# Expert-routed feed-forward block, rotary self-attention, second expert-routed feed-forward block

A Trainium2 kernel in raw Bass, and a series of changes to it. Each change is traced through the code, then its result is given.

The kernel runs `ffn(0)`, then attention over eight batches of 256 tokens, then `ffn(1)`, with one instruction queue per engine inside a single block. Attention is software-pipelined in turns `i` of sixteen steps `n`: the tensor engine computes scores, transposes and value products, the scalar engine exponentials, the vector engine row maxima and copies, and GpSimd the splitting of maxima into parts and the spreading of values. The sync queue moves tensors and transposes query and key rows by DMA. Buffers such as `vx`, `qkT` and `parts` have two halves chosen by batch parity, `probs` has eight head slots, and the PSUM banks are reused by name. Counting semaphores such as `pv_done`, `st_filled`, `s_reduced`, `m_split` and `qk_turned` order producers against their readers.

## The inputs

The reference program's inputs, by name, type and shape:

~~~text
L0_attn_x: float32 [8, 256, 128]
L0_attn_W_q: float32 [128, 128]
L0_attn_W_k: float32 [128, 128]
L0_attn_W_v: float32 [128, 128]
L0_attn_W_o: float32 [128, 128]
L0_ffn_gate_w: float32 [8, 128]
L0_ffn_shared_gate: float32 [256, 128]
L0_ffn_shared_up: float32 [256, 128]
L0_ffn_shared_down: float32 [128, 256]
L0_ffn_r_gate: float32 [8, 256, 128]
L0_ffn_r_up: float32 [8, 256, 128]
L0_ffn_r_down: float32 [8, 128, 256]
~~~

## The kernel

This version passes the check below. Parts that the changes do not touch are left out, as marked.

~~~python
from contextlib import ExitStack
import concourse.bass as bass
from concourse import mybir
from concourse.alu_op_type import AluOpType as ALU
import numpy as np
ACT = mybir.ActivationFunctionType
AX = mybir.AxisListType
F32 = mybir.dt.float32
BF16 = mybir.dt.bfloat16
I32 = mybir.dt.int32
U32 = mybir.dt.uint32
P = 128
D = 128
B, L = 8, 256
H, DH = 16, 8
F = 256
E = 8
N = B * L
TILES = N // P
CHUNK = 4
CHUNKS = TILES // CHUNK
SLOT_TILES = TILES + E - 1
FIRST = (4, 12)
STEP = [(slice(0, f), slice(f, TILES)) for f in FIRST]
BEFORE_RSTD = 3
HELD = 4
SURE = FIRST[1] - (E - 1)
LOADS = [(0, 2), (2, SURE), (SURE, 8), (8, 12), (12, 16), (16, 20), (20, SLOT_TILES)]
HOME = [f + E - 1 for f in FIRST]
PIECES = [(0, 2), (2, 4), (4, 8), (8, 12), (12, 14), (14, TILES)]
LOAD_OF = [k for k, (j0, j1) in enumerate(LOADS) for j in range(j0, j1)]
ROW = D + 1
EPS = 1e-5
KROWS = 64
MCOL = 6 * DH
QUADS = H // 4
def build(nc, x_in, wqkv_in, wo_in, wgate_in, shgu_in, shdn_in, rgu_in, rdn_in, tab_in, tabb_in, out):
    ctx = ExitStack()
    with ctx:
        def sb(name, shape, dt):
            return ctx.enter_context(nc.sbuf_tensor(name, shape, dt))
        def sem(name):
            return ctx.enter_context(nc.semaphore(name))
        def sems(name, n):
            return [sem(f"{name}{i}") for i in range(n)]
# ... lines 46 to 111 left out
        xs_dram = nc.dram_tensor("xs_sorted", (SLOT_TILES * P, ROW), F32, kind="Internal").ap()
        xs_slots = xs_dram.rearrange("(j p) d -> p j d", p=P)
        y_dram = nc.dram_tensor("y_by_token", (N + SLOT_TILES * P, D), F32, kind="Internal").ap()
# ... lines 115 to 134 left out
        bank = [ctx.enter_context(nc.psum_tensor(f"bank{i}", [P, 512], F32)) for i in range(8)]
# ... lines 136 to 140 left out
        def logits_of(n, b):
            s = STEP[n][b]
            return logits_bank[n][b][:, 0:(s.stop - s.start) * E]
        def turned_bank(n, c):
            return bank[2 * n + c % 2]
# ... lines 146 to 174 left out
            def __init__(self, eng, s):
                self.eng, self.s, self.n = eng, s, 0
            def note(self, ins):
                ins.then_inc(self.s, 1)
                self.n += 1
            def link(self, ins):
                ins.then_inc(self.s, 1)
                self.n += 1
                self.eng.wait_ge(self.s, self.n)
        HH = H // 2
        AHEAD = 5
        def part_at(u, t, q, rows):
            return parts[u][:, t, :, q, :, rows]
        def by_half(a_):
            return a_.rearrange("p (f h d) -> p f h d", f=2, d=DH)
        class Turn:
            def __init__(self, i):
                self.i, self.u, self.v = i, i % 2, 1 - i % 2
                has = lambda k: 0 <= i + k < B
                self.e, self.m, self.pr, self.nx, self.nx2, self.f = (has(k) for k in (0, 1, 2, 3, 4, -1))
            def unit(self, n):
                k = n + H - HH + AHEAD
                b, half, k = (self.i + k // H, k % H // HH, k % HH)
                return (b, half, k) if 0 <= b < B else None
            def early(self, late):
                c = self.i - late - (B - CHUNKS)
                return c if 0 <= c < CHUNKS - 1 else None
        def work_of(name):
            return work[uses.index(name) % 2]
        def st_bank(i, h):
            return (H * i + h) % 3
        def attention(turn):
            for i in range(-2, B + 1):
                turn(Turn(i))
        def routed(turn):
            for j in range(-1, SLOT_TILES + 1):
                turn(j, j % 2, lambda d, j=j: 0 <= j + d < SLOT_TILES)
        block = ctx.enter_context(nc.Block())
        @block.sync
        def _(sp):
            def turn_rows(b, half, t):
                u, s = b % 2, slice(t * P, (t + 1) * P)
                sp.wait_ge(part3, 2 * b + t + 1)
                if b >= 2:
                    sp.wait_ge(st_filled, H * (b - 2) + HH * (half + 1))
                sp.dma_start_transpose(
                    qkT[u][:, half, :, :, s].rearrange("p q r s -> p (q r) s"),
                    parts[u][:, t, half].rearrange("p q h c -> p (q h c)")).then_inc(qk_turned[half][u], 16)
            def attention_rows(batches):
                for b in batches:
                    for half in range(2):
                        for t in range(2):
                            turn_rows(b, half, t)
            xv = x_in.rearrange("p (c i d) -> c p i d", i=CHUNK, d=D)
            sp.dma_start(x[:, 0:CHUNK, :], xv[0]).then_inc(x_loaded[0], 16)
            sp.dma_start(tab[:], tab_in).then_inc(tab_loaded, 16)
            sp.dma_start(tabb[:], tabb_in).then_inc(tab_loaded, 16)
            sp.dma_start(wgate[:], wgate_in).then_inc(gate_loaded, 16)
            for c in range(1, CHUNKS):
                sp.dma_start(x[:, c * CHUNK:(c + 1) * CHUNK, :], xv[c]).then_inc(x_loaded[c], 16)
            sp.dma_start(shgu[:], shgu_in).then_inc(shw_loaded, 16)
            sp.dma_start(shdn[:], shdn_in).then_inc(shw_loaded, 16)
            sp.wait_ge(slots_set, 1)
            sp.dma_start(xs_slots, xg[:]).then_inc(slots_cleared, 16)
            sp.dma_start(rgu[:], rgu_in).then_inc(rw_loaded, 16)
            sp.dma_start(rdn[:], rdn_in).then_inc(rw_loaded, 16)
            sp.dma_start(wqkv[:], wqkv_in).then_inc(aw_loaded, 16)
            sp.dma_start(wo[:], wo_in).then_inc(aw_loaded, 16)
            for n in range(2):
                for k, (j0, j1) in enumerate(LOADS):
# ... lines 245 to 270 left out
        def _(pool):
# ... lines 272 to 274 left out
            g.memset(zero[:], 0.0).then_inc(consts_set, 1)
            pool.wait_ge(consts_set, 2)
            def ffn_rstd(n, c):
                pool.wait_ge(ln_stats, n * CHUNKS + c + 1)
                s = slice(c * CHUNK, (c + 1) * CHUNK)
                st.link(g.tensor_scalar_add(rstd[:, s], meanvar[:, s, 1], EPS))
                g.tensor_tensor(rstd[:, s], rstd[:, s], neghalf[:, s], ALU.pow).then_inc(ln_rstd, 1)
            def scatter(n, b, tiles):
                pool.wait_ge(slot_ready, 2 * n + b + 1)
                pool.wait_ge(slots_cleared, 16 * (n + 1))
                first = STEP[n][b].start
                done = sum(STEP[m][b].stop - STEP[m][b].start for m in range(n))
                for i in tiles:
                    pool.wait_ge(xs_ready[b], done + i - first + 1)
                    g.indirect_dma_start(
                        xs_dram, bass.IndirectOffsetOnAxis(ap=slot[:, i:i + 1], axis=0), xs[:, i, :], None,
                        bounds_check=SLOT_TILES * P - 1, oob_is_err=False).then_inc(scattered[b], 16)
            def scatter_results(n):
                for j in range(SLOT_TILES):
                    pool.wait_ge(xg_loaded[LOAD_OF[j]], 16 * (n + 1))
                    pool.wait_ge(ys_ready, n * SLOT_TILES + j + 1)
                    g.indirect_dma_start(
                        y_dram, bass.IndirectOffsetOnAxis(ap=xg[:, j, D:ROW].bitcast(U32), axis=0), ys[:, j, :], None,
                        bounds_check=N + SLOT_TILES * P - 1, oob_is_err=False).then_inc(y_scattered[int(j >= HOME[n])], 16)
                    if n == 0:
                        beside_routed(j)
# ... lines 301 to 305 left out
            scatter(0, 1, range(FIRST[0], TILES))
            pool.wait_ge(consts_set, 4)
            pool.wait_ge(buffers_cleared, 2)
            for u in range(2):
                v5 = vx[u][:].rearrange("p t (f s g) c -> p (t f) s g c", f=2, s=2)
# ... lines 311 to 314 left out
            def turn(T, piece=None):
                i, u, v = T.i, T.u, T.v
                def split_max(b, half):
                    w, h0 = b % 2, half * HH
                    pool.wait_ge(s_reduced, H * b + HH * half + HH)
                    m = negmax[:, w, :, h0:h0 + HH]
                    mc = [parts[w][:, :, half, 0, :, MCOL + k] for k in range(3)]
                    st.link(g.tensor_copy(mc[0], m))
                    st.link(g.tensor_tensor(mrem[:], m, mc[0], ALU.subtract))
                    st.link(g.tensor_copy(mc[1], mrem[:]))
                    g.tensor_tensor(mc[2], mrem[:], mc[1], ALU.subtract).then_inc(m_split, 1)
                def clear_max_parts():
                    pool.wait_ge(filled["mb"], i + 1)
                    for t in range(2):
                        g.memset(part_at(u, t, 0, slice(MCOL, MCOL + 3)), 0.0)
                def rotate(t):
                    pool.wait_ge(roped, 2 * (i + 2) + t + 1)
                    g.tensor_tensor(rot[:, t, :], rc[:, t, :], rs[:, t, :], ALU.add).then_inc(rotated, 1)
                def remainder(t):
                    pool.wait_ge(part1, 2 * (i + 2) + t + 1)
                    for q in range(2):
                        cols = slice(q * D, (q + 1) * D)
                        ins = g.tensor_tensor(by_half(rem[:, t, cols]), by_half(rot[:, t, cols]), part_at(u, t, q, slice(2 * DH, 3 * DH)), ALU.subtract)
                    ins.then_inc(rem_ready, 1)
                def third(t):
                    pool.wait_ge(part2, 2 * (i + 2) + t + 1)
                    for q, at in ((0, 3), (1, 0)):
                        ins = g.tensor_tensor(
                            part_at(u, t, q, slice(at * DH, (at + 1) * DH)), by_half(rem[:, t, q * D:(q + 1) * D]),
                            part_at(u, t, q, slice(5 * DH, 6 * DH)), ALU.subtract)
                    ins.then_inc(part3, 1)
                def values(t):
                    vs = vstage[:, v, t, :].rearrange("p (f s g d) -> p f s g d", f=2, s=2, g=4)
                    vd = vx[v][:, t].rearrange("p (f s g) c -> p f s g c", f=2, s=2)
                    for k in range(2):
                        ins = g.tensor_copy(vd[:, :, k, :, k * DH:(k + 1) * DH], vs[:, :, k])
                    if t == 1:
                        ins.then_inc(vx_ready, 1)
                def inverse_std():
                    pool.wait_ge(a_stats, i + 4)
                    st.link(g.tensor_scalar_add(rstd2[:, v, :], meanvar2[:, v, :, 1], EPS))
                    g.tensor_tensor(rstd2[:, v, :], rstd2[:, v, :], neghalf[:, 0:2], ALU.pow).then_inc(a_rstd, 1)
                def normalise_rows(t):
                    pool.wait_ge(a_rstd, i + 4)
                    g.tensor_scalar(xn2[:, v, t, :], x[:, 2 * (i + 3) + t, :], meanvar2[:, v, t, 0:1], rstd2[:, v, t:t + 1],
                                    ALU.subtract, ALU.mult).then_inc(a_xn, 1)
                def spread_values():
                    pool.wait_ge(emptied["qkv1"], i + 2)
                    if i >= 1:
                        pool.wait_ge(pv_done, 8 * i)
                    values(0)
                    values(1)
                if piece == "deviation":
                    inverse_std()
                    return
                if i == -2:
                    return
                if i == -1:
                    rotate(0)
                    rotate(1)
                    remainder(0)
                    remainder(1)
                    third(0)
                    third(1)
                    spread_values()
                    split_max(0, 0)
                    inverse_std()
                    normalise_rows(0)
                    normalise_rows(1)
                    return
                if T.e:
                    split_max(i, 1)
                if T.pr:
                    rotate(0)
                    rotate(1)
                    clear_max_parts()
                if T.nx:
                    inverse_std()
                if T.pr:
                    remainder(0)
                if T.nx:
                    normalise_rows(0)
                if T.pr:
                    remainder(1)
                if T.nx:
                    normalise_rows(1)
                if T.pr:
                    third(0)
                if T.m:
                    split_max(i + 1, 0)
                if T.pr:
                    third(1)
# ... lines 407 to 410 left out
            def beside_routed(j):
                if j == 13:
                    turn(Turn(-3), "deviation")
                if j == 15:
                    turn(Turn(-2), "deviation")
# ... lines 416 to 423 left out
        def _(act):
            a = nc.scalar
            def copy_chunk(n, c):
                act.wait_ge(xT_filled, n * CHUNKS + c + 1)
                a.copy(xnT[:, c * 512:(c + 1) * 512], turned_bank(n, c)[:]).then_inc(xT_copied, 1)
            def tanh(n, b):
                act.wait_ge(top_ready, 2 * n + b + 1)
                a.activation(tanh_half[:, STEP[n][b]], top[:, STEP[n][b]], ACT.Tanh, scale=0.5).then_inc(tanh_ready, 1)
            def scale(n, b, tiles):
                act.wait_ge(score_ready, 2 * n + b + 1)
                for i in tiles:
                    a.activation(xs[:, i, 0:D], xn[:, i, :], ACT.Copy, scale=score[:, i:i + 1]).then_inc(xs_ready[b], 1)
            def silu(n, c):
                act.wait_ge(sg_filled, n * CHUNKS + c + 1)
                if n * CHUNKS + c:
                    act.wait_ge(sh_ready, n * CHUNKS + c)
                for k in range(2):
                    ins = a.activation(sgate[:, k, :], gate_bank[k][:], ACT.Silu)
                    ins.then_inc(ssilu, 1)
            def ffn(n):
                if n == 0:
                    copy_chunk(n, 0)
                    copy_chunk(n, 1)
                    tanh(n, 0)
                    copy_chunk(n, 2)
                    copy_chunk(n, 3)
                    scale(n, 0, range(FIRST[0]))
                    tanh(n, 1)
                    silu(n, 0)
                    scale(n, 1, range(FIRST[0], 10))
                    silu(n, 1)
                    scale(n, 1, range(10, TILES))
                    silu(n, 2)
                else:
                    scale(n, 0, range(HELD, FIRST[1]))
                    silu(n, 1)
                    copy_chunk(n, CHUNKS - 1)
                    tanh(n, 1)
                    silu(n, 2)
                    scale(n, 1, range(FIRST[1], TILES))
                silu(n, 3)
                r = n * SLOT_TILES
                def copy_gT(j):
                    act.wait_ge(gT_filled, r + j + 1)
                    a.copy(xgT[:, j % 2, :], gT_bank[j % 2][:, 0:P]).then_inc(gT_copied, 1)
                def turn(j, u, has):
                    if has(1):
                        act.wait_ge(gu_filled, r + j + 2)
                        if r + j + 1 >= 2:
                            act.wait_ge(rh_ready, r + j)
                        a.activation(rsg[:, 1 - u, :], gu_bank[1 - u][:, 0:F], ACT.Silu).then_inc(rsilu, 1)
                    if has(3):
                        copy_gT(j + 3)
                    if has(0):
                        act.wait_ge(hT_filled, r + j + 1)
                        if r + j >= 2:
                            act.wait_ge(ry_filled, r + j - 1)
                        a.copy(rhT[:, u, :, :].rearrange("p k s -> p (k s)"), hT_bank[:, 0:2 * P]).then_inc(hT_copied, 1)
                    if n == 0 and j >= 21 and j < 23:
                        attention_turn(Turn(-2), j - 21)
                copy_gT(0)
                copy_gT(1)
                routed(turn)
            def attention_turn(T, piece=None):
                i, u, v = T.i, T.u, T.v
                def exponentials(h):
                    act.wait_ge(st_filled, 16 * i + h + 1)
                    if i >= 1 or h >= 8:
                        act.wait_ge(pv_done, 8 * i + h // 2 - 3)
                    a.activation(probs[:, h % 8, :], stbank[st_bank(i, h)][:], ACT.Exp, scale=float(DH) ** -0.5).then_inc(exp_done, 1)
                def copy_queries(name):
                    w, seq, half = (u, i, 1) if name == "mb" else (v, i + 1, 0)
                    act.wait_ge(filled[name], seq + 1)
                    a.copy(qkT[w][:, half, 0].rearrange("p r s -> p (r s)"), work_of(name)[:].bitcast(BF16)).then_inc(emptied[name], 1)
                def part(t, rows, src, into, ready, done):
                    act.wait_ge(ready, 2 * (i + 2) + t + 1)
                    if ready is rotated and i >= 0:
                        act.wait_ge(filled["mb"], i + 1)
                    for q in range(2):
                        part_of = by_half(src[:, t, q * D:(q + 1) * D])
                        dst = part_at(u, t, q, slice(0, MCOL)).rearrange("p f h (s d) -> p f h s d", s=6)[:, :, :, into[q], :]
                        ins = a.copy(dst, part_of.unsqueeze(3).to_broadcast([P, 2, HH, rows, DH]))
                    ins.then_inc(done, 1)
                def copy_turned():
                    act.wait_ge(filled["xT"], i + 4)
                    a.copy(xnT2[:, v, :], work_of("xT")[:, 0:L]).then_inc(emptied["xT"], 1)
                first = lambda t: part(t, 3, rot, (slice(0, 6, 2), slice(1, 4)), rotated, part1)
                second = lambda t: part(t, 2, rem, (slice(1, 6, 4), slice(4, 6)), rem_ready, part2)
                if piece is not None:
                    first(piece)
                    return
                if i == -2:
                    second(0)
                    second(1)
                    copy_turned()
                    return
                for n in range(H):
                    if T.e:
                        exponentials(n)
                    if i == -1 and n == 10:
                        a.activation(table_use[:, 1:2], neghalf[:, 0:1], ACT.Exp)
                    if n == 2 and T.f:
                        act.wait_ge(pv_done, 8 * i)
                        a.copy(pvs[:].rearrange("p f s -> p (f s)"), pvbank[:]).then_inc(pv_copied, 1)
                    if i == B and n == 4:
                        silu(1, 0)
                    if n == 4 and T.pr:
                        first(0)
                    if n == 6 and T.pr:
                        first(1)
                    if n == 7 and T.pr:
                        second(0)
                    if n == (8 if i == -1 else 9) and T.pr:
                        second(1)
                    if n == 8 and T.f:
                        act.wait_ge(filled["oT"], i)
                        a.copy(oT[:], work_of("oT")[:, 0:L]).then_inc(emptied["oT"], 1)
                    if n == 12 and T.m:
                        copy_queries("ma")
                    if n == 13 and T.nx and i >= 0:
                        copy_turned()
                    if i == B - 1 and n == 11:
                        tanh(1, 0)
                    if i == B and n == 0:
                        a.activation(table_use[:, 2:3], neghalf[:, 0:1], ACT.Silu)
                        scale(1, 0, range(HELD))
            act.wait_ge(consts_set, 2)
            a.activation(table_use[:, 0:1], neghalf[:, 0:1], ACT.Silu)
            for u in range(2):
                a.copy(parts[u][:].bitcast(F32).rearrange("p t f q h c -> p (t f q h c)"), zero[:].to_broadcast([P, 2048])).then_inc(buffers_cleared, 1)
            ffn(0)
            attention(attention_turn)
            ffn(1)
        @block.vector
        def _(dve):
            v_ = nc.vector
            st = Steps(dve, dve_step)
            def normalise(o_, x_, mv, r_):
                return v_.tensor_scalar(o_, x_, mv, r_, ALU.subtract, ALU.mult)
            def moments(n, c):
                if n == 0:
                    dve.wait_ge(x_loaded[c], 16)
                else:
                    dve.wait_ge(emptied["wo"], 2 * c + 2)
                for i in range(c * CHUNK, (c + 1) * CHUNK):
                    ins = v_.bn_stats(stats[:, i, :], x[:, i, :])
# ... lines 570 to 573 left out
            def normalise_chunk(n, c):
                dve.wait_ge(ln_rstd, n * CHUNKS + c + 1)
                for i in range(c * CHUNK, (c + 1) * CHUNK):
                    ins = normalise(xn[:, i, :], x[:, i, :], meanvar[:, i, 0:1], rstd[:, i:i + 1])
                    ins.then_inc(xn_ready, 1)
            def copy_chunk(n, c):
                dve.wait_ge(xT_filled, n * CHUNKS + c + 1)
                v_.tensor_copy(xnT[:, c * 512:(c + 1) * 512], turned_bank(n, c)[:]).then_inc(xT_copied, 1)
            def choose(n, b):
                s = STEP[n][b]
# ... lines 584 to 595 left out
            def weigh(n, b):
                s = STEP[n][b]
                dve.wait_ge(tanh_ready, 2 * n + b + 1)
                v_.tensor_scalar(score[:, s], tanh_half[:, s], 0.5, 0.5, ALU.mult, ALU.add).then_inc(score_ready, 1)
# ... lines 600 to 631 left out
            def find_experts(n):
                st.link(v_.tensor_tensor(ended[:], flat_limit.unsqueeze(1).to_broadcast([1, SLOT_TILES, 3 * E]),
                                         tile_row[0:1, :].unsqueeze(2).to_broadcast([1, SLOT_TILES, 3 * E]), ALU.is_le))
                st.link(v_.tensor_reduce(expertf[:], ended[:], AX.X, ALU.add))
                st.link(v_.tensor_copy(expert[:], expertf[:]))
                v_.tensor_scalar(expert[:], expert[:], E - 1, None, ALU.bitwise_and).then_inc(expert_ready, 1)
# ... lines 638 to 647 left out
            def ffn(n):
                def shared_add(c):
                    dve.wait_ge(sy_filled, n * CHUNKS + c + 1)
                    s = slice(c * CHUNK, (c + 1) * CHUNK)
                    xc = x[:, s, :].rearrange("p i d -> p (i d)")
                    v_.scalar_tensor_tensor(out=xc, in0=down_bank[:], scalar=0.5, in1=xc, op0=ALU.mult, op1=ALU.add).then_inc(sy_added, 1)
                if n == 0:
                    moments(n, 1)
                    normalise_chunk(n, 0)
                    moments(n, 2)
                    normalise_chunk(n, 1)
                    moments(n, 3)
                    choose(n, 0)
                    normalise_chunk(n, 2)
                    weigh(n, 0)
                    normalise_chunk(n, 3)
                    place(n, 0)
                    choose(n, 1)
                    weigh(n, 1)
                    place(n, 1)
                    shared_hidden(n, 0)
                    shared_hidden(n, 1)
                    shared_add(0)
                else:
                    moments(n, CHUNKS - 1)
                    normalise_chunk(n, CHUNKS - 1)
                    shared_add(0)
                    shared_hidden(n, 1)
                    choose(n, 1)
                    weigh(n, 1)
                    place(n, 1)
                for c in range(2, CHUNKS):
                    shared_hidden(n, c)
                    shared_add(c - 1)
                    if c == 2:
                        find_experts(n)
                shared_add(CHUNKS - 1)
                r = n * SLOT_TILES
                def turn(j, u, has):
                    if has(1):
                        dve.wait_ge(rsilu, r + j + 2)
                        if r + j >= 1:
                            dve.wait_ge(hT_filled, r + j)
                        v_.tensor_tensor(rh[:, 1 - u, :], rsg[:, 1 - u, :], gu_bank[1 - u][:, F:2 * F], ALU.mult).then_inc(rh_ready, 1)
                    if has(-1):
                        dve.wait_ge(ry_filled, r + j)
                        v_.tensor_copy(ys[:, j - 1, :], ry_bank[:, 0:D]).then_inc(ys_ready, 1)
                    if n == 0:
                        beside_routed(j)
                routed(turn)
                if n:
                    for k in range(len(PIECES)):
                        add_experts(n, k)
# ... lines 701 to 707 left out
            def turn(T, piece=None):
                i, u, v = T.i, T.u, T.v
                def copy_queries(name):
                    w, seq, half = (u, i, 1) if name == "mb" else (v, i + 1, 0)
                    dve.wait_ge(filled[name], seq + 1)
                    v_.tensor_copy(qkT[w][:, half, 0].rearrange("p r s -> p (r s)"), work_of(name)[:].bitcast(BF16)).then_inc(emptied[name], 1)
                def maxima(b, half, k):
                    w, h0 = b % 2, half * HH
                    dve.wait_ge(s_filled, H * b + HH * half + k + 1)
                    v_.tensor_reduce(negmax[:, w, :, h0 + k], sbank[(h0 + k) % 2][:].rearrange("p (t s) -> p t s", t=2),
                                     AX.X, ALU.max, negate=True).then_inc(s_reduced, 1)
                def rope(t):
# ... lines 720 to 733 left out
                    if i >= 0:
                        dve.wait_ge(vx_ready, i + 1)
                    v_.tensor_copy(vstage[:, u, t, :], bk[:, 2 * D:3 * D]).then_inc(emptied[name], 1)
                def tile(t, w=1):
                    return x[:, bass.ds(t, w), :].rearrange("p a d -> p (a d)")
# ... lines 739 to 746 left out
                def divide():
# ... lines 748 to 753 left out
                    for k in range(2):
                        ins = v_.tensor_tensor(ov[:, :, k], bk[:, :, :, k * DH:(k + 1) * DH],
                                               rv[:, :, :, k].unsqueeze(3).to_broadcast([P, 4, 4, DH]), ALU.mult)
                    ins.then_inc(emptied["back"], 1)
                def normalise_batch():
                    dve.wait_ge(a_rstd, i + 4)
                    for t in range(2):
                        ins = normalise(xn2[:, v, t, :], tile(2 * (i + 3) + t), meanvar2[:, v, t, 0:1], rstd2[:, v, t:t + 1])
                        ins.then_inc(a_xn, 1)
                def add_attention():
                    dve.wait_ge(filled["wo"], i)
                    v_.tensor_tensor(tile(2 * (i - 1), 2), work_of("wo")[:, 0:L], tile(2 * (i - 1), 2), ALU.add).then_inc(emptied["wo"], 1)
                def copy_turned():
                    dve.wait_ge(filled["xT"], i + 4)
                    v_.tensor_copy(xnT2[:, v, :], work_of("xT")[:, 0:L]).then_inc(emptied["xT"], 1)
                if piece == "rows":
                    add_experts(0, i + 3)
# ... lines 771 to 778 left out
                def rotate(t):
                    dve.wait_ge(roped, t + 1)
                    v_.tensor_tensor(rot[:, t, :], rc[:, t, :], rs[:, t, :], ALU.add).then_inc(rotated, 1)
                def remainder(t):
                    dve.wait_ge(part1, t + 1)
                    for q in range(2):
                        cols = slice(q * D, (q + 1) * D)
                        ins = v_.tensor_tensor(by_half(rem[:, t, cols]), by_half(rot[:, t, cols]), part_at(u, t, q, slice(2 * DH, 3 * DH)), ALU.subtract)
                    ins.then_inc(rem_ready, 1)
                def third(t):
                    dve.wait_ge(part2, t + 1)
                    for q, at in ((0, 3), (1, 0)):
                        ins = v_.tensor_tensor(
                            part_at(u, t, q, slice(at * DH, (at + 1) * DH)), by_half(rem[:, t, q * D:(q + 1) * D]),
                            part_at(u, t, q, slice(5 * DH, 6 * DH)), ALU.subtract)
                    ins.then_inc(part3, 1)
# ... lines 795 to 884 left out
        def _(pe):
            t_ = nc.tensor
            def mm(o_, l, r, start=True, stop=True, **k):
                return t_.matmul(o_, l, r, start=start, stop=stop, **k)
            def turn_chunk(n, c):
                pe.wait_ge(xn_ready, (n * CHUNKS + c + 1) * CHUNK)
                if c >= 2:
                    pe.wait_ge(xT_copied, n * CHUNKS + c - 1)
                for i in range(CHUNK):
                    ins = t_.transpose(turned_bank(n, c)[:, i * P:(i + 1) * P], xn[:, c * CHUNK + i, :], ident)
                ins.then_inc(xT_filled, 1)
            def logits(n, c):
                if n == 0 and c == 0:
                    pe.wait_ge(gate_loaded, 16)
                pe.wait_ge(xT_copied, n * CHUNKS + c + 1 + (n == 1 and c == 0))
                b = int(c * CHUNK >= FIRST[n])
                for i in range(c * CHUNK, (c + 1) * CHUNK):
# ... lines 902 to 925 left out
            def shared_up(n, c):
                k0 = n * CHUNKS + c
                if k0:
                    pe.wait_ge(sh_ready, k0)
                for k in range(2):
                    mm(up_bank[k][:], shgu[:, F + k * P:F + (k + 1) * P], xnT[:, c * 512:(c + 1) * 512]).then_inc(su_filled, 1)
            def shared_down(n, c):
                k0 = n * CHUNKS + c
# ... lines 934 to 941 left out
            def ffn(n):
# ... lines 943 to 962 left out
                else:
                    shared_gate(n, 1)
                    shared_up(n, 1)
                    pe.wait_ge(emptied["wo"], B)
                    shared_down(n, 0)
                    turn_chunk(n, CHUNKS - 1)
# ... lines 969 to 985 left out
                def turn_g(j):
                    if j < 2 or LOAD_OF[j] != LOAD_OF[j - 1]:
                        pe.wait_ge(xg_loaded[LOAD_OF[j]], 16 * (n + 1))
                    if r + j >= 2:
                        pe.wait_ge(gT_copied, r + j - 1)
                    t_.transpose(gT_bank[j % 2][:, 0:P], xg[:, j, 0:D], ident).then_inc(gT_filled, 1)
                def turn(j, u, has):
                    if has(1):
                        pe.wait_ge(gT_copied, r + j + 2)
                        if r + j >= 1:
                            pe.wait_ge(rh_ready, r + j)
                        mm(gu_bank[1 - u][:], xgT[:, 1 - u, :], rgu[:, bass.ds(experts[j + 1] * (2 * F), 2 * F)]).then_inc(gu_filled, 1)
                    if has(3):
                        turn_g(j + 3)
# ... lines 1000 to 1023 left out
            def attention_turn(T, piece=None):
                i, u, v = T.i, T.u, T.v
                def work_bank(name):
                    at = uses.index(name)
                    for back in range(2, 3 * len(uses), 2):
                        before_ = uses[(at - back) % len(uses)]
                        seq = i - (back - at + len(uses) - 1) // len(uses) + lag[before_]
                        if 0 <= seq < B:
                            pe.wait_ge(emptied[before_], seq + 1)
                            break
                    return work_of(name)
                def turn_parts(name):
                    w, half = (u, 1) if name == "mb" else (v, 0)
                    to = work_bank(name)[:].bitcast(BF16)
                    for pair in range(4):
                        for t in range(2):
                            at = (2 * pair + t) * P
                            ins = t_.transpose(to[:, at:at + P], parts[w][:, t, half, 0, 2 * pair:2 * pair + 2, :].rearrange("p a c -> p (a c)"), identb)
                    ins.then_inc(filled[name], 1)
                def scores(b, half, k):
                    at = H * b + HH * half + k
                    if k == 0:
                        pe.wait_ge(qk_turned[half][b % 2], 32 * (b // 2 + 1))
                    if at >= 2:
                        pe.wait_ge(s_reduced, at - 1)
                def score_part(b, half, k, t):
                    rows, at = slice(k % 2 * KROWS, (k % 2 + 1) * KROWS), H * b + HH * half + k
                    ins = mm(sbank[at % 2][:, t * L:(t + 1) * L], qkT[b % 2][rows, half, 0, k // 2, t * P:(t + 1) * P], qkT[b % 2][rows, half, 1, k // 2, :])
                    if t:
                        ins.then_inc(s_filled, 1)
                def scores_t(h):
                    if h % HH == 0:
                        pe.wait_ge(emptied[("ma", "mb")[h // HH]], i + 1)
                    if H * i + h >= 3:
                        pe.wait_ge(exp_done, H * i + h - 2)
                def score_t_part(h, k):
                    rows, half, r = slice(h % 2 * KROWS, (h % 2 + 1) * KROWS), h // HH, h % HH // 2
                    ins = mm(stbank[st_bank(i, h)][:, k * L:(k + 1) * L], qkT[u][rows, half, 1, r, k * P:(k + 1) * P], qkT[u][rows, half, 0, r, :])
                    if k:
                        ins.then_inc(st_filled, 1)
                def values(b, m):
                    if m == 0:
                        pe.wait_ge(vx_ready, b + 1)
                        if b >= 1:
                            pe.wait_ge(pv_copied, b)
                    pe.wait_ge(exp_done, H * b + 2 * m + 2)
                    f_, s2 = m // 4, m // 2 % 2
                    for c in range(2):
                        for h in (2 * m, 2 * m + 1):
                            g = h % 4
                            ins = mm(pvbank[32 * g:32 * g + 32, f_ * L:(f_ + 1) * L], vx[b % 2][:, c, h, :],
                                     probs[:, h % 8, c * L:(c + 1) * L], start=(s2 == 0 and c == 0), stop=(s2 == 1 and c == 1))
                    ins.then_inc(pv_done, 1)
                def project(t):
                    w = work_bank(f"qkv{t}")
                    if t == 0:
                        pe.wait_ge(emptied["xT"], i + 3)
                    mm(w[:, 0:3 * D], xnT2[:, u, t * P:(t + 1) * P], wqkv[:]).then_inc(filled[f"qkv{t}"], 1)
                def turn_back():
                    w = work_bank("back")
                    pe.wait_ge(pv_copied, i)
                    for c in range(4):
                        ins = t_.transpose(w[:, c * P:(c + 1) * P], pvs[:, c % 2, (c // 2) * P:(c // 2 + 1) * P], ident)
                    ins.then_inc(filled["back"], 1)
                def turn_out():
                    w = work_bank("oT")
                    pe.wait_ge(emptied["back"], i)
                    for t in range(2):
                        ins = t_.transpose(w[:, t * P:(t + 1) * P], oatt[:, t, :], ident)
                    ins.then_inc(filled["oT"], 1)
                def project_out():
                    w = work_bank("wo")
                    pe.wait_ge(emptied["oT"], i)
                    for t in range(2):
                        ins = mm(w[:, t * P:(t + 1) * P], oT[:, t * P:(t + 1) * P], wo[:])
                    ins.then_inc(filled["wo"], 1)
                def turn_normalised():
                    w = work_bank("xT")
                    pe.wait_ge(a_xn, 2 * (i + 3) + 2)
                    for t in range(2):
                        ins = t_.transpose(w[:, t * P:(t + 1) * P], xn2[:, v, t, :], ident)
                    ins.then_inc(filled["xT"], 1)
# ... lines 1106 to 1118 left out
                for n in range(H):
# ... lines 1120 to 1131 left out
                        for c in range(2):
                            pe.wait_ge(s_reduced, H * B)
                            turn_chunk(1, c)
                    if i == B - 1 and n == 6:
                        turn_chunk(1, 2)
                    if i == B - 1 and n in (7, 8, 9):
                        logits(1, n - 7)
                    if i == B - 1 and n == 13:
                        count(1, 0)
                    if i == B and n == 4:
                        pe.wait_ge(exp_done, H * B)
                        shared_gate(1, 0)
                    if i == B and n == 6:
                        pe.wait_ge(pv_copied, B)
                        shared_up(1, 0)
                    if n in (0, 2) and T.f:
                        values(i - 1, 6 + n // 2)
                    if n in (1, 3) and T.pr and i >= 0:
                        project(n // 2)
                    if n == 5 and T.e:
                        pe.wait_ge(m_split, 2 * i + 2)
                        turn_parts("mb")
                    if n == 6 and T.e:
                        values(i, 0)
                    if n in (6, 8, 10, 12, 14) and T.e:
                        values(i, n // 2 - 2)
                    if n == (4 if i == B else 7) and T.f:
                        turn_back()
                    if n == 9 and T.f:
                        turn_out()
                    if n == 11 and T.f:
                        project_out()
                    if n == 13 and T.m:
                        pe.wait_ge(m_split, 2 * (i + 1) + 1)
                        turn_parts("ma")
                    if n == (15 if i == -1 else 14) and T.nx:
                        turn_normalised()
            expert_regs = [pe.alloc_register(f"expert{k}") for k in range(SLOT_TILES)]
            ffn(0)
            for s_ in (gT_copied, rh_ready, hT_copied, ys_ready):
                pe.wait_ge(s_, SLOT_TILES)
            attention(attention_turn)
            ffn(1)
TAB_COLS = P + 4 * DH + 4 * E + 2 * E * E + E + SLOT_TILES + TILES + SLOT_TILES
TABB_COLS = 3 * P
def tables():
    f = np.float32
    freqs = np.exp((-np.log(10000.0)).astype(f) * np.arange(0, DH, 2, dtype=f) / f(DH)).astype(f)
    angle = (np.arange(L, dtype=f)[:, None] * freqs).astype(f)
    by_tile = lambda a: a.reshape(2, P, DH).transpose(1, 0, 2).reshape(P, 2 * DH)
    cos = by_tile(np.repeat(np.cos(angle), 2, axis=1))
    sin = by_tile(np.stack([-np.sin(angle), np.sin(angle)], axis=-1))
    row = lambda a: np.tile(np.asarray(a, f).reshape(1, -1), (P, 1))
    ones = np.ones((E, E))
    tab = np.concatenate([np.eye(P, dtype=f), cos, sin, row([np.arange(1, 17) * P, np.arange(16) * P + 1]),
                          row(P * np.concatenate([np.triu(ones, 1), np.tril(ones, -1)], axis=1)), row(np.arange(E) - E),
                          row(np.arange(SLOT_TILES) * P), np.arange(N, dtype=f).reshape(P, TILES), N + np.arange(SLOT_TILES * P, dtype=f).reshape(-1, P).T], axis=1)
    tabb = np.concatenate([np.eye(P), np.triu(np.ones((P, P)), 1), np.ones((P, P))], axis=1)
    return np.ascontiguousarray(tab, f), tabb
def kernel(L0_attn_x, L0_attn_W_q, L0_attn_W_k, L0_attn_W_v, L0_attn_W_o, L0_ffn_gate_w, L0_ffn_shared_gate,
           L0_ffn_shared_up, L0_ffn_shared_down, L0_ffn_r_gate, L0_ffn_r_up, L0_ffn_r_down):
# ... lines 1193 to 1212 left out
    aps = [nc.dram_tensor("in_" + k, v.shape, mybir.dt.from_np(v.dtype), kind="ExternalInput").ap() for k, v in arrays.items()]
    out = nc.dram_tensor("out_x", (P, TILES * D), F32, kind="ExternalOutput").ap()
# ... lines 1215 to 1218 left out
~~~

## The check

Each version is built for the chip and then run in the instruction-level simulator with its race detector on. The run must end, and the outputs must be finite and agree with the reference within bounds. A version can fail by a data race (a PSUM bank conflict among them), a semaphore race, a deadlock, NaN or inf, wrong values, a read of memory that it has not written, or a refusal by the build. The simulator fills memory that was never written with NaN and refuses most reads of bytes that still belong to an earlier tile.

## Change 1, to the kernel above

~~~diff
--- before.py
+++ after.py
@@ -361,7 +361,7 @@
                 def spread_values():
                     pool.wait_ge(emptied["qkv1"], i + 2)
                     if i >= 1:
-                        pool.wait_ge(pv_done, 8 * i)
+                        pool.wait_ge(pv_done, 4 * i)
                     values(0)
                     values(1)
                 if piece == "deviation":
@@ -489,7 +489,7 @@
                 def exponentials(h):
                     act.wait_ge(st_filled, 16 * i + h + 1)
                     if i >= 1 or h >= 8:
-                        act.wait_ge(pv_done, 8 * i + h // 2 - 3)
+                        act.wait_ge(pv_done, 4 * i + (h // 4 - 1))
                     a.activation(probs[:, h % 8, :], stbank[st_bank(i, h)][:], ACT.Exp, scale=float(DH) ** -0.5).then_inc(exp_done, 1)
                 def copy_queries(name):
                     w, seq, half = (u, i, 1) if name == "mb" else (v, i + 1, 0)
@@ -523,7 +523,7 @@
                     if i == -1 and n == 10:
                         a.activation(table_use[:, 1:2], neghalf[:, 0:1], ACT.Exp)
                     if n == 2 and T.f:
-                        act.wait_ge(pv_done, 8 * i)
+                        act.wait_ge(pv_done, 4 * i)
                         a.copy(pvs[:].rearrange("p f s -> p (f s)"), pvbank[:]).then_inc(pv_copied, 1)
                     if i == B and n == 4:
                         silu(1, 0)
@@ -540,7 +540,7 @@
                         a.copy(oT[:], work_of("oT")[:, 0:L]).then_inc(emptied["oT"], 1)
                     if n == 12 and T.m:
                         copy_queries("ma")
-                    if n == 13 and T.nx and i >= 0:
+                    if n == 14 and T.nx and i >= 0:
                         copy_turned()
                     if i == B - 1 and n == 11:
                         tanh(1, 0)
@@ -1061,19 +1061,30 @@
                     ins = mm(stbank[st_bank(i, h)][:, k * L:(k + 1) * L], qkT[u][rows, half, 1, r, k * P:(k + 1) * P], qkT[u][rows, half, 0, r, :])
                     if k:
                         ins.then_inc(st_filled, 1)
-                def values(b, m):
-                    if m == 0:
+                def values(b, k):
+                    if k == 0:
                         pe.wait_ge(vx_ready, b + 1)
                         if b >= 1:
                             pe.wait_ge(pv_copied, b)
-                    pe.wait_ge(exp_done, H * b + 2 * m + 2)
-                    f_, s2 = m // 4, m // 2 % 2
+                    pe.wait_ge(exp_done, H * b + 4 * k + 4)
+                    f_, s2 = k // 2, k % 2
                     for c in range(2):
-                        for h in (2 * m, 2 * m + 1):
-                            g = h % 4
+                        for g in range(4):
+                            h = 4 * k + g
                             ins = mm(pvbank[32 * g:32 * g + 32, f_ * L:(f_ + 1) * L], vx[b % 2][:, c, h, :],
                                      probs[:, h % 8, c * L:(c + 1) * L], start=(s2 == 0 and c == 0), stop=(s2 == 1 and c == 1))
                     ins.then_inc(pv_done, 1)
+                def unread(n):
+                    if n < 7:
+                        to = work[1]
+                        pe.wait_ge(emptied["wo"], i - 1)
+                    elif n < 10:
+                        to = bank[2]
+                        pe.wait_ge(xT_copied, CHUNKS + 3)
+                    else:
+                        to = work[0]
+                        pe.wait_ge(emptied["oT"], i)
+                    mm(to[:], onesb, shgu[:].bitcast(BF16)[:, 0:512])
                 def project(t):
                     w = work_bank(f"qkv{t}")
                     if t == 0:
@@ -1144,17 +1155,17 @@
                     if i == B and n == 6:
                         pe.wait_ge(pv_copied, B)
                         shared_up(1, 0)
-                    if n in (0, 2) and T.f:
-                        values(i - 1, 6 + n // 2)
+                    if n == 2 and T.f:
+                        values(i - 1, 3)
                     if n in (1, 3) and T.pr and i >= 0:
                         project(n // 2)
                     if n == 5 and T.e:
                         pe.wait_ge(m_split, 2 * i + 2)
                         turn_parts("mb")
-                    if n == 6 and T.e:
-                        values(i, 0)
-                    if n in (6, 8, 10, 12, 14) and T.e:
-                        values(i, n // 2 - 2)
+                    if n in (6, 10, 14) and T.e:
+                        values(i, n // 4 - 1)
+                    if i == B - 1 and n >= 3 and n != 7:
+                        unread(n)
                     if n == (4 if i == B else 7) and T.f:
                         turn_back()
                     if n == 9 and T.f:
@@ -1164,7 +1175,7 @@
                     if n == 13 and T.m:
                         pe.wait_ge(m_split, 2 * (i + 1) + 1)
                         turn_parts("ma")
-                    if n == (15 if i == -1 else 14) and T.nx:
+                    if n == 15 and T.nx:
                         turn_normalised()
             expert_regs = [pe.alloc_register(f"expert{k}") for k in range(SLOT_TILES)]
             ffn(0)
~~~

The change groups `values` by four heads per `pv_done` increment, rescales the waits on it, moves `copy_turned` and `turn_normalised` a step later, and adds `unread` matmuls in turn `B - 1`. Two things are to be checked: whether each new `pv_done` threshold covers the last reads of `probs` and `vx` and the last writes of `pvbank`, and whether each `unread` wait is reachable and frees its bank.

`values(b, k)` now raises `pv_done` four times per batch, from its last matmul. The slot that `exponentials(h)` reuses was last read by call `(h - 8) // 4` of its batch, or for h below 8 by call `h // 4 + 2` of batch i - 1; both give `4 * i + (h // 4 - 1)`. `vx[v]` and `pvbank` were last used by batch i - 1, which ends at `4 * i`. The thresholds cover their buffers.

`unread` runs in turn 7. `emptied["wo"]` reaches 6 in turn 6, `xT_copied` at 7 follows `turn_chunk(1, 2)` into `bank[2]`, and `emptied["oT"]` reaches 7 after `turn_out` at n == 9. Each wait can be met.

The operand decides. `shgu[:].bitcast(BF16)[:, 0:512]` cuts 256 four-byte weights per partition into halves. A low half is mantissa bits, of which bf16 reads eight as its exponent. All ones occurs about once in 256, so 128 × 256 low halves yield some 128 nonfinite operands, first at n == 3. `unread` raises no `filled` count, so a chip would release no reader; the simulator refuses the operand.

Verdict: it produces NaN or inf.

Result: the version produced NaN or inf.

~~~text
NonfiniteError: shgu has 132 nan elements, 0.201416015625%
~~~

## Change 2, to the kernel above

~~~diff
--- before.py
+++ after.py
@@ -523,7 +523,7 @@
                     if i == -1 and n == 10:
                         a.activation(table_use[:, 1:2], neghalf[:, 0:1], ACT.Exp)
                     if n == 2 and T.f:
-                        act.wait_ge(pv_done, 8 * i)
+                        act.wait_ge(pv_done, 4 * i)
                         a.copy(pvs[:].rearrange("p f s -> p (f s)"), pvbank[:]).then_inc(pv_copied, 1)
                     if i == B and n == 4:
                         silu(1, 0)
~~~

The change lowers the `pv_done` threshold before the scalar engine copies `pvbank` into `pvs` from `8 * i` to `4 * i`. Two things are to be checked: whether all eight `values` calls of batch `i - 1` are ordered before the copy reads `pvbank`, and whether `pv_copied` still tells `turn_back` that `pvs` holds that batch's finished sums.

`values` ends in `ins.then_inc(pv_done, 1)` and runs eight times per batch, so batch i - 1 is finished at `8 * i`. Its last two calls are issued in tensor turn i, at n == 0 and n == 2. In turn 1 the copy now waits for 4, which ends at `values(0, 3)`. `exponentials(2)`, ahead of it on the scalar queue, awaits 8 + 1 - 3 = 6, which ends at `values(0, 5)`; its `st_filled` count names score matmuls. No awaited count includes `values(0, 7)`.

That call accumulates heads 14 and 15 into partitions 64 to 127 of `pvbank`, while the copy reads all 128 partitions of the same bank. The PSUM page of the Trainium skill allows no two engines in one bank and quadrant at once, so the write and the read race.

`pv_copied` is raised by this copy and is what `turn_back` awaits before it transposes `pvs`. It no longer says that the sums of heads 14 and 15 are complete. That is a second fault; the conflict at the copy is met first.

Verdict: it fails with a data race.

Result: the version failed with a data race.

~~~text
PsumBankConflict: PSUM bank conflict (core 0): Activation READ(bank7) and the earlier PE WRITE(bank7) both use PSUM bank 7, partitions 64-95, and nothing orders them: the earlier instruction is PE instruction #408 and engine Activation is only synchronized with PE instructions through #405. Two engines may not access one 2048-byte PSUM bank within the same 32-partition quadrant at the same time, reads included and whether or not their bytes overlap (here partitions 64-95 on PE and 0-127 on Activation): the bank is one single-ported RAM per partition and the hardware does not arbitrate. On trn2 the NEFF runs to completion and NRT reports TRAINIUM_NC_ERROR_TYPE_PSUM_COLLISION (NRT_EXEC_COMPLETED_WITH_ERR, code 1004), a colliding read can return corrupted data and a colliding Activation or DVE write is mostly dropped; measured for every pairing of a PE write, an Activation read or write and a DVE read or write in one block, clean across quadrants and across banks. Order the two with a semaphore wait, or put them on different banks. (neuron-cc's scheduler fences such pairs, in a pass concourse does not run; Tile serializes the accesses to each PSUM bank.)
[cut]
~~~

## Change 3, to the kernel above

~~~diff
--- before.py
+++ after.py
@@ -361,7 +361,7 @@
                 def spread_values():
                     pool.wait_ge(emptied["qkv1"], i + 2)
                     if i >= 1:
-                        pool.wait_ge(pv_done, 8 * i)
+                        pool.wait_ge(pv_done, 4 * i)
                     values(0)
                     values(1)
                 if piece == "deviation":
~~~

The change lowers the `pv_done` threshold in the GpSimd engine's `spread_values` from `8 * i` to `4 * i`. Two things are to be checked: whether every `values` matmul of batch `i - 1` that reads `vx[v]` is ordered before `spread_values` overwrites that buffer, and whether the engine's earlier waits in the turn, such as `s_reduced` in `split_max`, supply any ordering the new threshold does not.

In turn i `spread_values` writes `vx[v]`, last read by the eight `values` calls of batch i - 1. The last of them, `values(i - 1, 7)`, is issued at n == 2 of tensor turn i. `pv_done` gains eight per batch, so at i = 1 a count of 4 ends at `values(0, 3)`. The new threshold alone does not protect the buffer.

`values(b, 0)` awaits `vx_ready` at b + 1, so each turn from 0 to 6 must spread values; GpSimd's printed steps run without a gap from `split_max(i, 1)` to `third(1)`, and the call follows them. Up to turn 5, `clear_max_parts` has awaited `filled["mb"]` at i + 1, raised at n == 5 of tensor turn i. In turn 6, `split_max(i + 1, 0)` has awaited `s_reduced` at 120, which needs the score unit (7, 0, 7), placed by `unit` at n == 10.

Both stand behind `values(i - 1, 7)` on the tensor queue. The TensorE page of the Trainium skill says matmuls complete in program order, so the reads are finished before the overwrite.

Verdict: it passes the check.

Result: the version passed the check.
